# A change to a kernel

A Trainium2 kernel in Tile for eight cores. Each change is traced through the code before it is run; then its result is given, and at the end why.

## The inputs

From the reference program:

~~~python
kernel_name = 'mk_macaron_d1_jaxref_r4_376ae8'
~~~

The reference program's inputs, by name, type and shape, before any split over the cores:

~~~text
L0_attn_x: bfloat16 [4, 2048, 256]
L0_attn_Wk: bfloat16 [256, 256]
L0_attn_Wv: bfloat16 [256, 256]
L0_attn_Wr: bfloat16 [256, 256]
L0_attn_Wo: bfloat16 [256, 256]
L0_attn_time_decay: bfloat16 [256]
L0_attn_time_first: bfloat16 [256]
L0_attn_mixer_scale: bfloat16 [256]
L0_attn_Wfc: bfloat16 [1024, 256]
L0_attn_Wmlp: bfloat16 [256, 1024]
L0_attn_mlp_scale: bfloat16 [256]
L0_ffn_Wq: bfloat16 [256, 256]
L0_ffn_bq: bfloat16 [256]
L0_ffn_Wk: bfloat16 [256, 256]
L0_ffn_bk: bfloat16 [256]
L0_ffn_Wv: bfloat16 [256, 256]
L0_ffn_bv: bfloat16 [256]
L0_ffn_Wp: bfloat16 [256, 256]
L0_ffn_bp: bfloat16 [256]
L0_ffn_Wr: bfloat16 [15, 256]
L0_ffn_br: bfloat16 [15]
L0_ffn_Ws: bfloat16 [2, 256]
L0_ffn_bs: bfloat16 [2]
L0_ffn_temperature: bfloat16 [16, 1, 1]
L0_ffn_query_embedding: bfloat16 [16, 1, 16]
~~~

## The kernel

This version passes the check below. Parts that the changes do not touch are left out, as marked.

~~~python
import contextlib
import numpy as np
import concourse.bass as bass
from concourse import mybir
F32 = mybir.dt.float32
BF = mybir.dt.bfloat16
AF = mybir.ActivationFunctionType
OP = mybir.AluOpType
AX = mybir.AxisListType
ET = mybir.EngineType
GRP = [list(range(8))]
EPS = 1e-5
RMS_EPS = 1e-6
NB = 4
W = 256
LAT = 180.0
class Chain:
    def __init__(self, prio, gen=None):
        self.prio, self.gen, self.t, self.last, self.req = prio, gen, 0.0, "DVE", ("dve", 0)
class Sched:
    def __init__(self):
        self.clk = {"PE": 0.0, "ACT": 0.0, "DVE": 0.0}
        self.misc_q, self.lock, self.cur, self.gens = [0.0], None, Chain(0), []
        self.cols = 0.0
    def add(self, e, cost):
        c = self.cur
        start = max(self.clk[e], c.t + (LAT if c.last != e else (0.0 if e == "PE" else 50.0)))
        self.clk[e] = c.t = start + cost
        c.last = e
    def spawn(self, prio, gen, t=None):
        c = Chain(prio, gen)
        c.t = self.cur.t if t is None else t
        self.gens.append(c)
        self.gens.sort(key=lambda g: g.prio)
    def hold(self):
        self.lock = self.cur
    def free(self):
        self.misc_q, self.lock = [self.cur.t], None
# ... lines 39 to 52 left out
        old, self.cur = self.cur, c
# ... lines 54 to 63 left out
        self.cur = old
    def can(self, c, limit):
        t = self.start(c)
        if t is None:
            return False
        k = c.req[0]
        if k == "until":
            return True
        if k == "pe":
            return t + c.req[1] <= limit
        if k == "act":
            return t <= self.clk["ACT"] + 100
        return t <= max(self.clk["DVE"], self.clk["ACT"] - 700) + 100
    def fill(self, limit):
        go = True
        while go:
            go = False
            for c in list(self.gens):
                if self.can(c, limit):
                    self.step(c)
                    go = True
                    break
    def force(self):
        best = None
        for c in self.gens:
            t = self.start(c)
            if t is not None:
                t += 300.0 * min(c.prio, 10)
                if best is None or t < best[0]:
                    best = (t, c)
        assert best is not None, [(c.prio, c.req) for c in self.gens]
        self.step(best[1])
class Eng:
    def __init__(self, eng, name, st):
        self._e, self._n, self._st = eng, name, st
# ... lines 99 to 125 left out
def input_shard_spec():
    return {"L0_attn_x": (("core_a", "core_b"), None, None)}
def kernel(tc, ins, outs):
    nc = tc.nc
    out = outs[0]
    st = Sched()
    V, S, G, T = Eng(nc.vector, "DVE", st), Eng(nc.scalar, "ACT", st), nc.gpsimd, Eng(nc.tensor, "PE", st)
# ... lines 133 to 142 left out
    with es:
# ... lines 144 to 146 left out
        wk = es.enter_context(tc.sbuf_pool(name="wk", bufs=1))
        sm = es.enter_context(tc.sbuf_pool(name="sm", bufs=3))
        ptp = es.enter_context(tc.sbuf_pool(name="ptp", bufs=5))
        xch = es.enter_context(tc.sbuf_pool(name="xch", bufs=1))
# ... lines 151 to 153 left out
        def misc(shape, dt=F32):
            return pm.tile(shape, dt, name="misc", tag="misc")
        identb = cst.tile([128, 128], BF, name="identb")
        nc.gpsimd.dma_start(out=identb[:], in_=ident_d[:, :])
        x_sb = [act.tile([128, 4, 256], BF, name=f"x_{b}") for b in range(NB)]
        def load_x(b, s):
            start = b * 512 + (par * 256 if s == 0 else (256 - par * 256))
            nc.sync.dma_start(
                out=x_sb[b][:, 2 * s:2 * s + 2, :],
                in_=x_in[0, bass.ds(start, 256), :].rearrange("(t p) d -> p t d", p=128),
            )
        def load_w(key, rows, cols, eng):
            p = min(128, rows)
            t = nat.tile([p, (rows + 127) // 128, cols], BF, name=f"n_{key}")
            eng.dma_start(out=t[:], in_=ins[key][:, :].rearrange("(c p) d -> p c d", p=p))
            return t
        def bcast(key, n, ap=None):
            t = cst.tile([128, n], BF, name=f"b_{key}")
            src = ap if ap is not None else ins[key][:]
            nc.gpsimd.dma_start(out=t[:], in_=src.partition_broadcast(128))
            return t
# ... lines 175 to 186 left out
        zT1 = [act.tile([128, 2, 512], BF, name=f"zT1_{b}") for b in range(NB)]
        qpad = act.tile([128, 2, 4, 4, 32], BF, name="qpad")
        V.memset(qpad[:], 0.0)
        wqT = cst.tile([128, 2, 256], BF, name="wqT")
        wvT = cst.tile([128, 2, 256], BF, name="wvT")
        wkT = cst.tile([128, 2, 256], BF, name="wkT")
        wp_n = load_w("L0_ffn_Wp", 256, 256, nc.sync)
        g_n = nat.tile([17, 1, 256], BF, name="g_n")
# ... lines 195 to 204 left out
        def new_kv(nm):
            o = KV()
            o.nm = nm
            o.kT = [[act.tile([128, 512], BF, name=f"kT{nm}_{g}_{b}") for b in range(NB)] for g in range(2)]
            o.v = [act.tile([128, 4, 16, 17], BF, name=f"v{nm}_{b}") for b in range(NB)]
            for b in range(NB):
                G.memset(o.v[b][:, :, :, 16:17], 1.0)
            o.qT = [None] * NB
            o.mT = [None] * NB
            return o
        kv1 = new_kv("a")
        kv2 = new_kv("b")
        bg_ = cst.tile([128, 17], BF, name="bg")
# ... lines 218 to 220 left out
        bph = cst.tile([128, 256], F32, name="bph")
        G.tensor_scalar(bph[:], bp_b[:], 0.5, 0.0, OP.mult, OP.add)
        def chan(key, nm):
            t = cst.tile([128, 2], BF, name=nm + "_h")
            nc.gpsimd.dma_start(out=t[:], in_=ins[key][:].rearrange("(c p) -> p c", p=128))
            return t
# ... lines 227 to 230 left out
        parf = cst.tile([128, 1], F32, name="parf")
        nc.sync.dma_start(out=parf[:], in_=par_d[bass.ds(pid, 1), :].rearrange("o p -> p o"))
        iot = cst.tile([128, W], F32, name="iot")
        iot_d = nc.inline_tensor(np.arange(W, dtype=np.float32)[None, :], name="iota_c")
        nc.gpsimd.dma_start(out=iot[:], in_=iot_d[0, :].partition_broadcast(128))
        part = [act.tile([128, 2, 2, 8, 17], F32, name=f"part{b}") for b in range(NB)]
        okt = cst.tile([128, 2, 8], F32, name="okt")
        G.memset(okt[:], 1.0)
        etd = cst.tile([128, 2], F32, name="etd")
        ew = cst.tile([128, 2], F32, name="ew")
        dec = cst.tile([128, 2], F32, name="dec")
        eu = cst.tile([128, 2], F32, name="eu")
        ewp = cst.tile([128, 2, W], F32, name="ewp")
        sp = cst.tile([128, 16], F32, name="sp")
        qesp = cst.tile([128, 2, 16, 16], F32, name="qesp")
        es.enter_context(tc.manual_schedule(engines={ET.PE, ET.Activation, ET.DVE}))
        done = set()
        A, D = ("act", 0), ("dve", 0)
        def P(c=430, dep=None):
            c = c * 0.62
            return ("pe", c) if dep is None else ("pe", c, dep)
        def now():
            return st.cur.t
        def until(*keys):
            return ("until", lambda: all(k in done for k in keys))
        def acquire(k):
            return ("until", lambda: k not in held)
        held = set()
        one1 = cst.tile([1, 128], BF, name="one1")
        V.memset(one1[:], 1.0)
        mhalf = cst.tile([128, 4], F32, name="mhalf")
        G.memset(mhalf[:], -0.5)
        ones = cst.tile([128, 128], BF, name="ones")
        G.memset(ones[:], 1.0)
        onec = cst.tile([128, 1], BF, name="onec")
        G.memset(onec[:], 1.0)
        def rsqrt_act(dst):
            S.activation(dst, dst, AF.Ln)
            S.activation(dst, dst, AF.Exp, scale=-0.5)
        def rsqrt_pool(dst, add):
            n = 1
            for d in dst.shape[1:]:
                n *= d
            if add:
                G.tensor_scalar(dst, dst, add, None, OP.add)
            nh = mhalf[:, 0:n] if len(dst.shape) == 2 else mhalf[:, 0:n].rearrange("p (a b) -> p a b", b=dst.shape[2])
            G.tensor_tensor(dst, dst, nh, OP.pow)
            st.cur.t, st.cur.last = st.cur.t + LAT + 165 * n + 100, "POOL"
        def stats(xt, ts, nm="b"):
            bs = sm.tile([128, 4, 6], F32, name="bst", tag="bst")
            mv = sm.tile([128, 4, 2], F32, name="bmv", tag="bmv" + nm)
            for t in ts:
                V.bn_stats(bs[:, t, :], xt[:, t, :])
            for t in ts:
                V.bn_aggr(mv[:, t, :], bs[:, t, :])
            return mv
        def apply_ln(xt, dst, mv, rs, ts):
            for t in ts:
                V.tensor_scalar(dst[:, t, :], xt[:, t, :], mv[:, t, 0:1], rs[:, t:t + 1], OP.subtract, OP.mult)
        def two(first, second, dep=None):
            yield P(430, dep)
            st.hold()
            first()
            yield P(430)
            second()
        def transp(src, dst, ts):
            n = len(ts)
            pt = misc([128, 2, n, 128], BF)
            for c in range(2):
                for i, t in enumerate(ts):
                    T.transpose(pt[:, c, i, :], src[:, t, c * 128:(c + 1) * 128], identb[:])
            V.tensor_copy(dst, pt[:].rearrange("p c t q -> p c (t q)"))
            st.free()
        def transp4(src, dst):
            pt = misc([128, 2, 4, 128], BF)
            for c in range(2):
                for t in range(4):
                    T.transpose(pt[:, c, t, :], src[:, t, c * 128:(c + 1) * 128], identb[:])
                if c == 0:
                    st.hold()
                    yield P()
            V.tensor_copy(dst, pt[:].rearrange("p c t q -> p c (t q)"))
            st.free()
        def k_mm(p, g, zT, c, lo, hi):
            T.matmul(p[:, lo:hi], lhsT=wkT[:, c, 128 * g:128 * g + 128], rhs=zT[:, c, lo:hi], start=(c == 0), stop=(c == 1))
        def k_proj(kv, b, g, zT, dep):
            yield P(430, dep)
            st.hold()
            p = misc([128, 512])
            k_mm(p, g, zT, 0, 0, 512)
            yield P()
            k_mm(p, g, zT, 1, 0, 512)
            V.tensor_copy(kv.kT[g][b][:], p[:])
            st.free()
            done.add((kv.nm, "k", b, g, 0))
            done.add((kv.nm, "k", b, g, 1))
        def v_proj(kv, b, t2, zT, dep=None):
# ... lines 328 to 344 left out
        def kv_steps(kv, b, zT, dep):
            yield from k_proj(kv, b, 0, zT, dep)
            yield from v_proj(kv, b, 0, zT, dep)
            yield from v_proj(kv, b, 1, zT, dep)
            yield from k_proj(kv, b, 1, zT, dep)
        def q_transp(dst, src):
            p = misc([128, 4, W], BF)
            for g in range(4):
                for t in range(2):
                    T.transpose(p[:, g, t * 128:(t + 1) * 128], src[:, t, g].rearrange("p j d -> p (j d)"), identb[:])
                if g == 1:
                    st.hold()
                    yield P()
            V.tensor_copy(dst, p[:])
            st.free()
        def put_q(qf):
            for e in range(2):
                V.tensor_tensor(
                    qpad[:].rearrange("p t (g e) j d -> p (t g) e j d", e=2)[:, :, e, :, 16 * e:16 * e + 16],
                    qf[:].rearrange("p t (g j e d) -> p (t g) j e d", j=4, e=2, d=16)[:, :, :, e, :],
                    qesp[:].rearrange("p t (g j e) d -> p (t g) j e d", j=4, e=2)[:, :, :, e, :], OP.add,
                )
        def q_steps(kv, b, zT, safe=False):
# ... lines 368 to 371 left out
            qf = wk.tile([128, 2, 256], F32, name="qf", tag="qf")
# ... lines 373 to 380 left out
            sq = wk.tile([128, 2, 256], F32, name="sq", tag="sq")
            V.tensor_tensor(sq[:], qf[:], qf[:], OP.mult)
            ss = sm.tile([128, 32], F32, name="ss", tag="ss")
# ... lines 384 to 397 left out
            kv.qT[b] = act.tile([128, 4, W], BF, name=f"qT{kv.nm}_{b}", tag=f"qT{b}")
            yield from q_transp(kv.qT[b][:], qpad)
            if safe:
                yield until(*[(kv.nm, "k", bb, g, s) for bb in range(NB) for g in range(2) for s in range(2)])
                mx = sm.tile([128, 2, 16, NB], F32, name="mx", tag="mx", bufs=1)
                for h in range(16):
                    g, j, e = h // 8, h % 8 // 2, h % 2
                    for t in range(2):
                        for bb in range(NB):
                            yield P()
                            p = misc([128, 512])
                            T.matmul(
                                p[:], lhsT=kv.qT[b][32 * j:32 * j + 32, 2 * g + e, t * 128:(t + 1) * 128],
                                rhs=kv.kT[g][bb][32 * j:32 * j + 32, :], start=True, stop=True,
                            )
                            V.tensor_reduce(mx[:, t, h, bb:bb + 1], p[:], axis=AX.X, op=OP.max)
                            st.free()
                yield D
                mr = sm.tile([128, 2, 16], F32, name="mr", tag="mr", bufs=1)
                V.tensor_reduce(mr[:], mx[:], axis=AX.X, op=OP.max)
                mpad = wk.tile([128, 2, 4, 4, 32], BF, name="mpad", tag="sq")
                V.memset(mpad[:], 0.0)
# ... lines 420 to 426 left out
                kv.mT[b] = wk.tile([128, 4, W], BF, name=f"mT{b}", tag=("x10", "x11", "y0", "y1")[b])
                yield from q_transp(kv.mT[b][:], mpad)
            held.discard("q")
            done.add((kv.nm, "q", b))
        def wtrans(nat_t, dst, o0, ic, n, p=128):
            pt = misc([128, n, p], BF)
            for o in range(n):
                T.transpose(pt[:, o, :], nat_t[:, o0 + o, ic * 128:(ic + 1) * 128], identb[0:p, 0:p])
            V.tensor_copy(dst, pt[:])
            st.free()
        def wtrans256(nat_t, dst4):
            pt = misc([128, 2, 2, 128], BF)
            for ic in range(2):
                for o in range(2):
                    T.transpose(pt[:, ic, o, :], nat_t[:, o, ic * 128:(ic + 1) * 128], identb[:])
            V.tensor_copy(dst4, pt[:])
            st.free()
        def o4(t):
            return t[:].rearrange("p c (o q) -> p c o q", o=2)
        part_used = {}
        def normalize(hdst, G2, src):
            rc = sm.tile([128, 2, 8], F32, name="rc", tag="rc")
            V.reciprocal(rc[:], src[:, :, :, 16])
            V.tensor_tensor(okt[:], okt[:], src[:, :, :, 16], OP.max)
            for q in range(2):
                V.tensor_tensor(
                    hdst[:, q, G2 * 128:(G2 + 1) * 128].rearrange("p (j d) -> p j d", d=16), src[:, q, :, 0:16],
                    rc[:, q, :].unsqueeze(2).to_broadcast([128, 8, 16]), OP.mult,
                )
            V.tensor_tensor(okt[:], okt[:], rc[:], OP.max)
        hts = {}
        def job(kv, qb, blocks):
            lastj = blocks[-1] == NB - 1
            def on_group(G2, acc):
                k = (kv.nm, qb, G2)
                pa = part[qb][:, G2]
                if k in part_used:
                    V.tensor_tensor(pa, acc, pa, OP.add)
                else:
                    V.tensor_copy(pa, acc)
                part_used[k] = 1
                acc_t[0] = st.cur.t
                if lastj:
                    st.spawn(-1, finish(G2))
            def finish(G2):
                yield D
                if (kv.nm, qb) not in hts:
                    hts[kv.nm, qb] = act.tile([128, 2, 256], BF, name=f"h{kv.nm}{qb}", tag=f"h{qb}")
                normalize(hts[kv.nm, qb], G2, part[qb][:, G2])
                done.add(("h" + kv.nm, qb, G2))
            keys = [(b, t) for b in blocks for t in range(4)]
            for G2 in range(2):
                for kt, (b, t) in enumerate(keys):
                    for j in range(4):
                        yield (kv, qb, G2, b, t, j, kt == 0 and j == 0, kt == len(keys) - 1 and j == 3, on_group)
        att = Chain(0)
        def ensure(keys):
            for r in keys:
                guard = 0
                while r not in done:
                    st.force()
                    guard += 1
                    assert guard < 20000, r
        def emit_qk(ch, shift):
            for (kv, qb, G2, b, t, j, first, last, fn) in ch:
                ensure([(kv.nm, "q", qb), (kv.nm, "k", b, G2, t // 2)])
            att.t, att.last = max(att.t, st.clk["PE"]), "PE"
            sc = ps.tile([128, 3, 512], F32, name="sc", tag="sc")
            for i, (kv, qb, G2, b, t, j, first, last, fn) in enumerate(ch):
                nc.tensor.matmul(
                    sc[:, i, :], lhsT=kv.kT[G2][b][32 * j:32 * j + 32, t * 128:(t + 1) * 128],
                    rhs=kv.qT[qb][32 * j:32 * j + 32, 2 * G2:2 * G2 + 2, :].rearrange("p e q -> p (e q)"),
                    start=True, stop=not shift,
                )
                if shift:
                    nc.tensor.matmul(
                        sc[:, i, :], lhsT=ones[32 * j:32 * j + 1, :],
                        rhs=kv.mT[qb][32 * j:32 * j + 1, 2 * G2:2 * G2 + 2, :].rearrange("p e q -> p (e q)"),
                        start=False, stop=True,
                    )
            st.clk["PE"] = max(st.clk["PE"], st.clk["ACT"] + LAT) + 390
            return sc, st.clk["PE"]
        cur = [None]
        acc_t = [0.0]
        live = [False]
        def new_acc():
            cur[0] = pacc.tile([128, 512], F32, name="acc", tag="acc")
        def keep_warm(n, start=False):
            for i in range(n):
                nc.tensor.matmul(cur[0][:, 272:512], lhsT=identb[:], rhs=wqT[:].rearrange("p c d -> p (c d)")[:, 0:240], start=start and i == 0, stop=False, skip_group_check=True)
                st.clk["PE"] += 126
                st.cols += 240
        def emit_av(items):
            for i, pt, (kv, qb, G2, b, t, j, first, last, fn) in items:
                ensure([(kv.nm, "v", b, t // 2)])
                if first:
                    st.clk["PE"] = max(st.clk["PE"], acc_t[0] + LAT)
                    new_acc()
                acc = cur[0][:, 0:272].rearrange("p (q h d) -> p q h d", q=2, h=8)
                live[0] = not last
                for gg in range(2):
                    h = 2 * j + gg
                    for q in range(2):
                        nc.tensor.matmul(
                            acc[:, q, h, :], lhsT=pt[:, i, gg * W + q * 128:gg * W + (q + 1) * 128],
                            rhs=kv.v[b][:, t, 8 * G2 + h, :],
                            start=(first and gg == 0 and q == 0), stop=(last and gg == 1 and q == 1),
                            skip_group_check=True,
                        )
                st.clk["PE"] += 120
                if last:
                    old, st.cur = st.cur, att
                    att.t, att.last = st.clk["PE"], "PE"
                    fn(G2, acc)
                    st.cur = old
        def run_stream(items, shift=False):
            chs = [items[i:i + 3] for i in range(0, len(items), 3)]
            scs = {0: emit_qk(chs[0], shift)}
            if len(chs) > 1:
                scs[1] = emit_qk(chs[1], shift)
            todo = []
            if not shift:
                new_acc()
                keep_warm(8, True)
                live[0] = True
            due = 0.0
            for c in range(len(chs)):
                n = len(chs[c])
                pt = ptp.tile([128, 3, 512], BF, name="pt", tag="pt")
                sc, ready = scs.pop(c)
                nc.scalar.activation(pt[:, 0:n, :], sc[:, 0:n, :], AF.Exp)
                st.clk["ACT"] = max(st.clk["ACT"], ready + LAT) + 51 + 427 * n
                if c + 2 < len(chs):
                    scs[c + 2] = emit_qk(chs[c + 2], shift)
                todo += [(i, pt, it) for i, it in enumerate(chs[c])]
                cut = len(todo)
                for k in range(1, len(todo)):
                    if todo[k][2][6] and c + 1 < len(chs):
                        cut = k
                        break
                if todo[0][2][6] and len(todo) <= 6 and c + 1 < len(chs) and acc_t[0] + LAT > st.clk["PE"] + 50:
                    cut = 0
                emit_av(todo[:cut])
                todo = todo[cut:]
                st.cols = 0.0
                limit = st.clk["ACT"] + 1331 + SLACK
                st.fill(limit)
                due = min(2400.0, due + WARM + (1200 if c % 6 == 5 else 0) - st.cols)
                if ("kv2", NB - 1) not in done and not shift and live[0] and due > 0:
                    n = min(int(due / 240 + 0.5), int((limit - st.clk["PE"]) / 126) + (2 if due > 1300 else 0))
                    keep_warm(max(0, n))
                    due -= 240 * max(0, n)
                due = max(due, 0.0)
        SLACK = 450
        WARM = 760
        sp_t = sm.tile([128, 16], F32, name="tabs", bufs=1)
        bst = sm.tile([128, 4, 6], F32, name="bst_r", bufs=1)
        mv0 = sm.tile([128, 4, 2], F32, name="bmv_r", bufs=1)
        rs0 = sm.tile([128, 4], F32, name="lrs_r", bufs=1)
        z0 = wk.tile([128, 4, 256], BF, name="z", tag="z")
        xa = x_sb[0]
        ra = ps.tile([128, 3, 1024], BF, name="sc", tag="sc")
        def wbank(k, nat_t):
            v = ra[:, k, 0:512].rearrange("p (c o q) -> p c o q", c=2, o=2)
            for ic in range(2):
                for o in range(2):
                    T.transpose(v[:, ic, o, :], nat_t[:, o, ic * 128:(ic + 1) * 128], identb[:])
            return v
        def bn(ts):
            for t in ts:
                V.bn_stats(bst[:, t, :], xa[:, t, :])
            for t in ts:
                V.bn_aggr(mv0[:, t, :], bst[:, t, :])
            V.tensor_scalar(rs0[:, ts[0]:ts[0] + 2], mv0[:, ts[0]:ts[0] + 2, 1], EPS, None, OP.add)
# ... lines 601 to 617 left out
        qb0 = pacc.tile([128, 2, 256], F32, name="acc", tag="acc")
# ... lines 619 to 622 left out
        sq = wk.tile([128, 2, 256], F32, name="sq", tag="sq")
# ... lines 624 to 632 left out
        ss = sm.tile([128, 32], F32, name="ss", tag="ss")
# ... lines 634 to 643 left out
        qf = wk.tile([128, 2, 256], F32, name="qf", tag="qf")
# ... lines 645 to 648 left out
        def kbank(g):
            p = ps.tile([128, 3, 512], F32, name="sc", tag="sc")[:, 0, :]
            for c in range(2):
                k_mm(p, g, zT1[0], c, 0, 512)
            S.activation(kv1.kT[g][0][:], p, AF.Copy)
            done.add(("a", "k", 0, g, 0))
            done.add(("a", "k", 0, g, 1))
# ... lines 656 to 659 left out
        kv1.qT[0] = act.tile([128, 4, W], BF, name="qTa_0", tag="qT0")
        def qt_half(hf, bank, evac):
            for i in range(2):
                for t in range(2):
                    T.transpose(bank[:, i, t * 128:(t + 1) * 128], qpad[:, t, 2 * hf + i].rearrange("p j d -> p (j d)"), identb[:])
            evac(kv1.qT[0][:, 2 * hf:2 * hf + 2, :], bank[:])
        qt_half(0, pacc.tile([128, 2, W], BF, name="acc", tag="acc"), V.tensor_copy)
# ... lines 667 to 673 left out
        def ln_all():
            for b in range(1, NB):
# ... lines 676 to 678 left out
                rs = sm.tile([128, 4], F32, name="lrs", tag="lrsk")
# ... lines 680 to 682 left out
                z = wk.tile([128, 4, 256], BF, name="z", tag="z")
# ... lines 684 to 688 left out
        def kv1_block(b):
            yield until(("zT1", b), "blk0")
            yield from kv_steps(kv1, b, zT1[b], zt1_t[b])
        wpT = cst.tile([128, 2, 256], BF, name="wpT")
        wgT = cst.tile([128, 2, 17], BF, name="wgT")
        w2k = cst.tile([128, 2, 256], BF, name="w2k")
        w2v = cst.tile([128, 2, 256], BF, name="w2v")
        w2r = cst.tile([128, 2, 256], BF, name="w2r")
        w2o = cst.tile([128, 2, 256], BF, name="w2o")
        wfc = cst.tile([128, 2, 1024], BF, name="wfc")
        wml = cst.tile([128, 8, 256], BF, name="wml")
        ms = cst.tile([128, 2], F32, name="ms")
        mls = cst.tile([128, 2], F32, name="mls")
        netd = cst.tile([128, 2], F32, name="netd")
        def q1_block(b):
            yield until(("zT1", b))
            st.cur.t = zt1_t[b]
            yield from q_steps(kv1, b, zT1[b])
        def weights():
            yield until(*[("a", "k", b, 1, 1) for b in range(NB)])
            yield P(430)
            wtrans256(wp_n, o4(wpT))
            for ic in range(2):
                yield P(100)
                wtrans(g_n, wgT[:, ic, :].unsqueeze(1), 0, ic, 1, 17)
            yield A
            S.activation(etd[:], td_h[:], AF.Exp)
            S.activation(eu[:], tf_h[:], AF.Exp)
            yield D
            V.tensor_scalar(netd[:], etd[:], -1.0, None, OP.mult)
            V.tensor_copy(ms[:], ms_h[:])
            V.tensor_copy(mls[:], mls_h[:])
            for o in range(2):
                V.tensor_scalar(w2o_n[:, o, :], w2o_n[:, o, :], ms[:, o:o + 1], None, OP.mult)
            yield A
            S.activation(ew[:], etd[:], AF.Exp, scale=-1.0)
            S.activation(dec[:], etd[:], AF.Exp, scale=-float(W))
            for c in range(2):
                S.activation(ewp[:, c, :], iot[:], AF.Exp, scale=netd[:, c:c + 1])
            w_t = now()
            for n_, d in ((w2k_n, w2k), (w2v_n, w2v), (w2r_n, w2r), (w2o_n, w2o)):
                yield P(430, w_t)
                wtrans256(n_, o4(d))
            for ic in range(2):
                for hf in range(2):
                    yield P(430, w_t)
                    wtrans(wfc_n, wfc[:, ic, 512 * hf:512 * hf + 512].rearrange("p (o q) -> p o q", o=4), 4 * hf, ic, 4)
            yield D
            for o in range(2):
                V.tensor_scalar(wml_n[:, o, :], wml_n[:, o, :], mls[:, o:o + 1], None, OP.mult)
            for o in range(2):
                for hf in range(2):
                    yield P()
                    pt = misc([128, 4, 128], BF)
                    for i in range(4):
                        ic = 4 * hf + i
                        T.transpose(pt[:, i, :], wml_n[:, o, ic * 128:(ic + 1) * 128], identb[:])
                    V.tensor_copy(wml[:, 4 * hf:4 * hf + 4, o * 128:(o + 1) * 128], pt[:])
                    st.free()
            done.add("w")
        def ffn_post(hb, res, dst, nm):
            yield P(430)
            hT = wk.tile([128, 2, W], BF, name="hT", tag="hT" + nm)
            transp(hb, hT[:], range(2))
            yield P(60)
            gp = misc([128, 2, 17])
            for q in range(2):
                for c in range(2):
                    T.matmul(gp[:, q, :], lhsT=hT[:, c, q * 128:(q + 1) * 128], rhs=wgT[:, c, :], start=(c == 0), stop=(c == 1))
            lg = sm.tile([128, 2, 20], F32, name="lg", tag="lg" + nm, bufs=1)
            V.tensor_tensor(lg[:, :, 0:17], gp[:], bg_[:].unsqueeze(1).to_broadcast([128, 2, 17]), OP.add)
            st.free()
            top = sm.tile([128, 2, 8], F32, name="top", tag="top")
            for q in range(2):
                V.max(top[:, q, :], lg[:, q, 0:15])
            smx = sm.tile([128, 2, 1], F32, name="smx", tag="smx")
            V.tensor_tensor(smx[:], lg[:, :, 15:16], lg[:, :, 16:17], OP.max)
            V.tensor_tensor(lg[:, :, 17:20], top[:, :, 0:3], top[:, :, 0:1].to_broadcast([128, 2, 3]), OP.subtract)
            V.tensor_tensor(lg[:, :, 15:17], lg[:, :, 15:17], smx[:].to_broadcast([128, 2, 2]), OP.subtract)
            V.tensor_tensor(lg[:, :, 0:15], lg[:, :, 0:15], top[:, :, 0:1].to_broadcast([128, 2, 15]), OP.subtract)
            yield A
            S.activation(lg[:], lg[:], AF.Exp)
            yield D
            sums = sm.tile([128, 3, 2], F32, name="sums", tag="sums")
            V.tensor_reduce(sums[:, 0, :], lg[:, :, 0:15], axis=AX.X, op=OP.add)
            V.tensor_reduce(sums[:, 1, :], lg[:, :, 15:17], axis=AX.X, op=OP.add)
            V.tensor_reduce(sums[:, 2, :], lg[:, :, 17:20], axis=AX.X, op=OP.add)
            rc = sm.tile([128, 2, 2], F32, name="grc", tag="grc")
            V.reciprocal(rc[:], sums[:, 0:2, :])
            gt = sm.tile([128, 2], F32, name="gt", tag="gt")
            V.tensor_tensor(gt[:], sums[:, 2, :], rc[:, 0, :], OP.mult)
            V.scalar_tensor_tensor(gt[:], gt[:], 3.0, lg[:, :, 16], OP.mult, OP.mult)
            V.tensor_tensor(gt[:], gt[:], lg[:, :, 15], OP.add)
            V.tensor_tensor(gt[:], gt[:], rc[:, 1, :], OP.mult)
            yield P()
            st.hold()
            p = misc([128, 2, 256])
            for q in range(2):
                if q:
                    yield P()
                for c in range(2):
                    T.matmul(p[:, q, :], lhsT=hT[:, c, q * 128:(q + 1) * 128], rhs=wpT[:, c, :], start=(c == 0), stop=(c == 1))
            for q in range(2):
                V.scalar_tensor_tensor(dst[:, q, :], p[:, q, :], gt[:, q:q + 1], res[:, q, :], OP.mult, OP.add)
            st.free()
        def allgather(mine, every, pat, stream):
            with tc.collective(replica_groups=GRP, shared_outs=[every[:]], sems=1, stream=stream) as cc:
                (recv,) = cc.sems
                cc.remote_dma_broadcast_einops(every[:], mine, remote_sem=recv, repeat=pat)
                cc.wait_inc(recv, 16, acquire=[every[:]])
        chain = {"C": None}
        x2rs = {}
        def mid(b, safe=False):
            nb = str(b % 2)
            yield until(("ha", b, 0), ("ha", b, 1), "w")
            yield until(*([("mid", b - 2)] if b >= 2 else []))
            xr = wk.tile([128, 2, 256], F32, name="xr", tag="y" + nb)
            G.tensor_tensor(xr[:], x_sb[b][:, 0:2, :], bph[:].unsqueeze(1).to_broadcast([128, 2, 256]), OP.add)
            x1 = wk.tile([128, 2, 256], F32, name="x1", tag="x1" + nb)
            yield from ffn_post(hts["a", b], xr, x1, nb)
            mv = stats(x1, range(2), nb)
            rr = sm.tile([128, 2, 2], F32, name="rr", tag="rr")
# ... lines 811 to 814 left out
            nrm = wk.tile([128, 2, 256], BF, name="nrm", tag="nrm" + nb)
            y = wk.tile([128, 2, 256], F32, name="y", tag="y" + nb)
            for t in range(2):
                V.tensor_scalar(nrm[:, t, :], x1[:, t, :], mv[:, t, 0:1], rr[:, 1, t:t + 1], OP.subtract, OP.mult)
            yield P(430)
            nT = wk.tile([128, 2, W], BF, name="nT", tag="nT" + nb)
            transp(nrm, nT[:], range(2))
            n_t = now()
            def proj(w, dep):
                yield P(430, dep)
                st.hold()
                p = misc([128, 2, W])
                for c in range(2):
                    if c:
                        yield P()
                    for ic in range(2):
                        T.matmul(p[:, c, :], lhsT=w[:, ic, c * 128:(c + 1) * 128], rhs=nT[:, ic, :], start=(ic == 0), stop=(ic == 1))
                return p
            kS = wk.tile([128, 2, W], F32, name="kS", tag="kS" + nb)
            p = yield from proj(w2k, n_t)
            V.tensor_copy(kS[:], p[:])
            st.free()
            kvv = wk.tile([128, 2, W], F32, name="kvv", tag="kvv" + nb)
# ... lines 838 to 840 left out
            stt = wk.tile([128, 2, W + 1], F32, name="stt", tag="stt" + nb)
            E = sm.tile([128, 2], F32, name="E", tag="E")
# ... lines 843 to 846 left out
            Eg = xch.tile([128, 8, 2], F32, name=f"Eg{b}", tag=f"Eg{b}")
# ... lines 848 to 853 left out
            sg = wk.tile([128, 2, W], F32, name="sg", tag="kS" + nb)
# ... lines 855 to 865 left out
            Ep = sm.tile([128, 2], F32, name="Ep", tag="Ep")
            V.tensor_copy(Ep[:], Eg[:, bass.ds(peer, 1), :].rearrange("p o f -> p (o f)"))
            df = sm.tile([128, 2], F32, name="df", tag="df")
            V.tensor_tensor(df[:], Ep[:], E[:], OP.subtract)
            Ee = sm.tile([128, 2], F32, name="Ee", tag="Ee")
            V.scalar_tensor_tensor(Ee[:], df[:], parf[:, 0:1], E[:], OP.mult, OP.add)
            mids = sm.tile([128, 2], F32, name="mids", tag="mids")
            init = sm.tile([128, 2], F32, name="init", tag="init")
            C = chain["C"]
# ... lines 875 to 882 left out
            rw = wk.tile([128, 2, W], BF, name="rw", tag="rw" + nb)
# ... lines 884 to 886 left out
            nC = cst.tile([128, 2], F32, name=f"C{b}", tag=f"C{b}")
            Eo = sm.tile([128, 2], F32, name="Eo", tag="Eo")
# ... lines 889 to 904 left out
            r2 = sm.tile([128, 2], F32, name="r2", tag="r2")
# ... lines 906 to 909 left out
            n2 = wk.tile([128, 2, 256], BF, name="n2", tag="nrm" + nb)
# ... lines 911 to 913 left out
            n2T = wk.tile([128, 2, W], BF, name="n2T", tag="nT" + nb)
# ... lines 915 to 919 left out
            h2 = wk.tile([128, 8, W], BF, name="h2", tag="h2")
            for m2 in range(4):
# ... lines 922 to 930 left out
                hu = wk.tile([128, 2, W], BF, name="hu", tag="hu", bufs=2)
                V.tensor_copy(hu[:], p[:])
                st.free()
                hl = wk.tile([128, 2, W], BF, name="hl", tag="hl")
                V.scalar_tensor_tensor(hl[:], hu[:], 0.5, hu[:], OP.mult, OP.max)
                V.tensor_tensor(h2[:, 2 * m2:2 * m2 + 2, :], hl[:], hl[:], OP.mult)
            x2 = wk.tile([128, 2, 256], F32, name="x2", tag="kvv" + nb)
            h_t = now()
            for q in range(2):
                for hh in range(4):
                    yield P()
                    if q == 0 and hh == 0:
                        st.hold()
                        p = misc([128, 2, 256])
                    for m in range(2 * hh, 2 * hh + 2):
                        T.matmul(p[:, q, :], lhsT=h2[:, m, q * 128:(q + 1) * 128], rhs=wml[:, m, :], start=(m == 0), stop=(m == 7))
# ... lines 947 to 950 left out
            rs = sm.tile([128, 4], F32, name="lrs", tag="lrs")
            V.tensor_scalar(rs[:, 0:2], mv[:, 0:2, 1], EPS, None, OP.add)
            if b % 2 == 0:
                x2rs[b // 2] = nat.tile([128, 4, 256], F32, name=f"x2r{b}", tag=("n_L0_attn_Wfc", "n_L0_attn_Wmlp")[b // 2])
            x2r = x2rs[b // 2][:, 2 * (b % 2):2 * (b % 2) + 2, :]
            G.tensor_tensor(x2r, x2[:], bph[:].unsqueeze(1).to_broadcast([128, 2, 256]), OP.add)
            rsqrt_pool(rs[:, 0:2], 0.0)
            yield D
            z2 = wk.tile([128, 2, 256], BF, name="z2", tag="nrm" + nb)
            apply_ln(x2, z2, mv, rs, (0, 1))
            yield until(*([("kv2", b - 2)] if b >= 2 else []))
            yield P(430)
            zT = act.tile([128, 2, 512], BF, name=f"zT2_{b}", tag="zT2", bufs=2)
            transp(z2, zT[:, :, 0:W], range(2))
            zm = wk.tile([128, 2 * W], BF, name="zm", tag="zm" + nb)
            V.tensor_copy(zm[:].rearrange("p (c n) -> p c n", c=2), zT[:, :, 0:W])
            zg = xch.tile([128, 8, 2 * W], BF, name=f"zg{b}", tag="g", bufs=2)
            allgather(zm[:], zg, "R p f -> S p R f", "z")
            done.add(("mid", b))
            st.spawn((25, 35, 39, 49)[b], kv2_block(b, zT, zg, st.cur.t + 7000, safe))
        def kv2_block(b, zT, zg, tz, safe):
            if not safe:
                yield from q_steps(kv2, b, zT)
            st.cur.t = max(st.cur.t, tz)
            yield D
            V.tensor_copy(zT[:, :, W:2 * W], zg[:, bass.ds(peer, 1), :].rearrange("p o (c n) -> p (o c) n", c=2))
            yield from kv_steps(kv2, b, zT, now())
            done.add(("kv2", b))
            if safe:
                V.tensor_copy(zT1[b][:, :, 0:W], zT[:, :, 0:W])
        def post(b, final=False):
            yield until(("hb", b, 0), ("hb", b, 1))
            o = wk.tile([128, 514], BF, name="o", tag="o")
            x2r = x2rs[b // 2][:, 2 * (b % 2):2 * (b % 2) + 2, :]
            yield from ffn_post(hts["b", b], x2r, o[:, 0:512].rearrange("p (t d) -> p t d", t=2), "0")
            if final:
                okm = sm.tile([128, 1], F32, name="okm", bufs=1)
                V.tensor_reduce(okm[:], okt[:].rearrange("p a b -> p (a b)"), axis=AX.X, op=OP.max)
                V.tensor_scalar(o[:, 512:513], okm[:], 1e30, None, OP.is_le)
                V.memset(o[:, 513:514], 0.0)
            n = 514 if final else 512
            og = xch.tile([128, 8, n], BF, name=f"og{b}", tag="g", bufs=2)
            allgather(o[:, 0:n], og, "R p f -> S p R f", "o")
            for r in range(8):
                row = b * 512 + (r % 2) * 256
                nc.sync.dma_start(
                    out=out[r // 2, row:row + 256, :].rearrange("(t p) d -> p t d", p=128),
                    in_=og[:, r, 0:512].rearrange("p (t d) -> p t d", t=2),
                )
            if final:
                fin["og"] = og
        fin = {}
        def drain():
            while st.gens:
                st.force()
        st.spawn(1, ln_all())
        for b in range(1, NB):
            st.spawn(1 + b, kv1_block(b))
            st.spawn((0, 6, 15, 18)[b], q1_block(b))
        st.spawn(7, weights())
        for b in range(NB):
            st.spawn(10 + 10 * b, mid(b))
            st.spawn(60, post(b, b == NB - 1))
        items = []
        for bl in ([0], [1], [2], [3]):
            items += job(kv1, 0, bl)
        for qb in range(1, NB):
            items += job(kv1, qb, range(NB))
        for qb, bl in ((0, [0]), (1, [0]), (0, [1]), (1, [1]), (2, [0, 1]), (0, [2]), (1, [2]), (2, [2]), (3, [0, 1, 2]), (0, [3]), (1, [3]), (2, [3]), (3, [3])):
            items += job(kv2, qb, bl)
        run_stream(items)
        drain()
        og = fin["og"]
        okr = sm.tile([128, 1], F32, name="okr", bufs=1)
        V.tensor_reduce(okr[:], og[:, :, 512], axis=AX.X, op=OP.min)
        okb = sm.tile([128, 1], BF, name="okb", bufs=1)
        V.tensor_copy(okb[:], okr[:])
        pk = misc([1, 1])
        T.matmul(pk[:], lhsT=okb[:], rhs=onec[:], start=True, stop=True)
        bad = sm.tile([1, 1], mybir.dt.int32, name="bad", bufs=1)
        V.tensor_scalar(bad[:], pk[:], 127.5, None, OP.is_lt)
        st.free()
        rv = nc.values_load(bad[0:1, 0:1], min_val=0, max_val=1)
        with tc.If(rv != 0, preferred_fallthrough_block=False):
            keep = {k for k in done if k in ("w",) or k[0] in ("a", "zT1") and k[1] != "q"}
            done.clear()
            done.update(keep)
            part_used.clear()
            hts.clear()
            x2rs.clear()
            for b in range(NB):
                st.spawn(0, q_steps(kv1, b, zT1[b], True))
                drain()
            items = []
            for b in range(NB):
                items += job(kv1, b, range(NB))
            run_stream(items, True)
            for b in range(NB):
                st.spawn(0, mid(b, True))
                drain()
            for b in range(NB):
                st.spawn(0, q_steps(kv2, b, zT1[b], True))
                drain()
            items = []
            for b in range(NB):
                items += job(kv2, b, range(NB))
            run_stream(items, True)
            for b in range(NB):
                st.spawn(0, post(b))
                drain()
~~~

## The check

Each version is built for the chip and then run in the instruction-level simulator with its race detector on. The run must end, and the outputs must be finite and agree with the reference within bounds. A version can fail by a data race, a semaphore race, a deadlock, NaN or inf, wrong values, a read of memory that it has not written, or a refusal by the build. The simulator fills memory that was never written with NaN and refuses most reads of bytes that still belong to an earlier tile. Tile gives a tile its slot at its first write; tiles of one tag take their slots in the order in which the code first writes them, while other ready work may be reordered; a deadlock over slots is found when the kernel is built.

## Change 1, to the kernel above

~~~diff
--- before.py
+++ after.py
@@ -444,17 +444,34 @@
         def o4(t):
             return t[:].rearrange("p c (o q) -> p c o q", o=2)
         part_used = {}
-        def normalize(hdst, G2, src):
+        def normalize(hdst, G2, src, qs=(0, 1)):
+            a, z = qs[0], qs[-1] + 1
             rc = sm.tile([128, 2, 8], F32, name="rc", tag="rc")
-            V.reciprocal(rc[:], src[:, :, :, 16])
-            V.tensor_tensor(okt[:], okt[:], src[:, :, :, 16], OP.max)
-            for q in range(2):
+            V.reciprocal(rc[:, a:z], src[:, a:z, :, 16])
+            V.tensor_tensor(okt[:, a:z], okt[:, a:z], src[:, a:z, :, 16], OP.max)
+            for q in qs:
                 V.tensor_tensor(
                     hdst[:, q, G2 * 128:(G2 + 1) * 128].rearrange("p (j d) -> p j d", d=16), src[:, q, :, 0:16],
                     rc[:, q, :].unsqueeze(2).to_broadcast([128, 8, 16]), OP.mult,
                 )
-            V.tensor_tensor(okt[:], okt[:], rc[:], OP.max)
+            V.tensor_tensor(okt[:, a:z], okt[:, a:z], rc[:, a:z], OP.max)
         hts = {}
+        def half_job(kv, qb, b, hf):
+            def on_group(G2, acc):
+                pa = part[qb][:, G2, hf]
+                V.tensor_tensor(pa, acc[:, hf], pa, OP.add)
+                acc_t[0] = st.cur.t
+                st.spawn(-1, fin_half(G2))
+            def fin_half(G2):
+                yield D
+                if (kv.nm, qb) not in hts:
+                    hts[kv.nm, qb] = act.tile([128, 2, 256], BF, name=f"h{kv.nm}{qb}", tag=f"h{qb}")
+                normalize(hts[kv.nm, qb], G2, part[qb][:, G2], (hf,))
+                done.add(("h" + kv.nm, qb, G2, hf))
+            for G2 in range(2):
+                for t in range(4):
+                    for jp in range(2):
+                        yield (kv, qb, G2, b, t, (jp, hf), t == 0 and jp == 0, t == 3 and jp == 1, on_group)
         def job(kv, qb, blocks):
             lastj = blocks[-1] == NB - 1
             def on_group(G2, acc):
@@ -493,6 +510,15 @@
             att.t, att.last = max(att.t, st.clk["PE"]), "PE"
             sc = ps.tile([128, 3, 512], F32, name="sc", tag="sc")
             for i, (kv, qb, G2, b, t, j, first, last, fn) in enumerate(ch):
+                if isinstance(j, tuple):
+                    for s in range(2):
+                        o = 64 * j[0] + 32 * s
+                        nc.tensor.matmul(
+                            sc[:, i, 256 * s:256 * s + 256], lhsT=kv.kT[G2][b][o:o + 32, t * 128:(t + 1) * 128],
+                            rhs=kv.qT[qb][o:o + 32, 2 * G2:2 * G2 + 2, 128 * j[1]:128 * j[1] + 128],
+                            start=True, stop=True,
+                        )
+                    continue
                 nc.tensor.matmul(
                     sc[:, i, :], lhsT=kv.kT[G2][b][32 * j:32 * j + 32, t * 128:(t + 1) * 128],
                     rhs=kv.qT[qb][32 * j:32 * j + 32, 2 * G2:2 * G2 + 2, :].rearrange("p e q -> p (e q)"),
@@ -524,15 +550,15 @@
                     new_acc()
                 acc = cur[0][:, 0:272].rearrange("p (q h d) -> p q h d", q=2, h=8)
                 live[0] = not last
-                for gg in range(2):
-                    h = 2 * j + gg
-                    for q in range(2):
-                        nc.tensor.matmul(
-                            acc[:, q, h, :], lhsT=pt[:, i, gg * W + q * 128:gg * W + (q + 1) * 128],
-                            rhs=kv.v[b][:, t, 8 * G2 + h, :],
-                            start=(first and gg == 0 and q == 0), stop=(last and gg == 1 and q == 1),
-                            skip_group_check=True,
-                        )
+                if isinstance(j, tuple):
+                    dst = [(j[1], 4 * j[0] + u) for u in range(4)]
+                else:
+                    dst = [(u % 2, 2 * j + u // 2) for u in range(4)]
+                for u, (q, h) in enumerate(dst):
+                    nc.tensor.matmul(
+                        acc[:, q, h, :], lhsT=pt[:, i, 128 * u:128 * u + 128], rhs=kv.v[b][:, t, 8 * G2 + h, :],
+                        start=(first and u == 0), stop=(last and u == 3), skip_group_check=True,
+                    )
                 st.clk["PE"] += 120
                 if last:
                     old, st.cur = st.cur, att
@@ -746,49 +772,52 @@
                     V.tensor_copy(wml[:, 4 * hf:4 * hf + 4, o * 128:(o + 1) * 128], pt[:])
                     st.free()
             done.add("w")
-        def ffn_post(hb, res, dst, nm):
+        def ffn_post(hb, res, dst, nm, ts=(0, 1)):
+            n = len(ts)
             yield P(430)
             hT = wk.tile([128, 2, W], BF, name="hT", tag="hT" + nm)
-            transp(hb, hT[:], range(2))
+            transp(hb, hT[:, :, 0:128 * n], ts)
             yield P(60)
-            gp = misc([128, 2, 17])
-            for q in range(2):
+            gp = misc([128, n, 17])
+            for q in range(n):
                 for c in range(2):
                     T.matmul(gp[:, q, :], lhsT=hT[:, c, q * 128:(q + 1) * 128], rhs=wgT[:, c, :], start=(c == 0), stop=(c == 1))
-            lg = sm.tile([128, 2, 20], F32, name="lg", tag="lg" + nm, bufs=1)
-            V.tensor_tensor(lg[:, :, 0:17], gp[:], bg_[:].unsqueeze(1).to_broadcast([128, 2, 17]), OP.add)
+            lgt = sm.tile([128, 2, 20], F32, name="lg", tag="lg" + nm, bufs=1)
+            lg = lgt[:, 0:n, :]
+            V.tensor_tensor(lg[:, :, 0:17], gp[:], bg_[:].unsqueeze(1).to_broadcast([128, n, 17]), OP.add)
             st.free()
             top = sm.tile([128, 2, 8], F32, name="top", tag="top")
-            for q in range(2):
+            for q in range(n):
                 V.max(top[:, q, :], lg[:, q, 0:15])
             smx = sm.tile([128, 2, 1], F32, name="smx", tag="smx")
-            V.tensor_tensor(smx[:], lg[:, :, 15:16], lg[:, :, 16:17], OP.max)
-            V.tensor_tensor(lg[:, :, 17:20], top[:, :, 0:3], top[:, :, 0:1].to_broadcast([128, 2, 3]), OP.subtract)
-            V.tensor_tensor(lg[:, :, 15:17], lg[:, :, 15:17], smx[:].to_broadcast([128, 2, 2]), OP.subtract)
-            V.tensor_tensor(lg[:, :, 0:15], lg[:, :, 0:15], top[:, :, 0:1].to_broadcast([128, 2, 15]), OP.subtract)
+            V.tensor_tensor(smx[:, 0:n], lg[:, :, 15:16], lg[:, :, 16:17], OP.max)
+            V.tensor_tensor(lg[:, :, 17:20], top[:, 0:n, 0:3], top[:, 0:n, 0:1].to_broadcast([128, n, 3]), OP.subtract)
+            V.tensor_tensor(lg[:, :, 15:17], lg[:, :, 15:17], smx[:, 0:n].to_broadcast([128, n, 2]), OP.subtract)
+            V.tensor_tensor(lg[:, :, 0:15], lg[:, :, 0:15], top[:, 0:n, 0:1].to_broadcast([128, n, 15]), OP.subtract)
             yield A
-            S.activation(lg[:], lg[:], AF.Exp)
+            S.activation(lg, lg, AF.Exp)
             yield D
             sums = sm.tile([128, 3, 2], F32, name="sums", tag="sums")
-            V.tensor_reduce(sums[:, 0, :], lg[:, :, 0:15], axis=AX.X, op=OP.add)
-            V.tensor_reduce(sums[:, 1, :], lg[:, :, 15:17], axis=AX.X, op=OP.add)
-            V.tensor_reduce(sums[:, 2, :], lg[:, :, 17:20], axis=AX.X, op=OP.add)
+            V.tensor_reduce(sums[:, 0, 0:n], lg[:, :, 0:15], axis=AX.X, op=OP.add)
+            V.tensor_reduce(sums[:, 1, 0:n], lg[:, :, 15:17], axis=AX.X, op=OP.add)
+            V.tensor_reduce(sums[:, 2, 0:n], lg[:, :, 17:20], axis=AX.X, op=OP.add)
             rc = sm.tile([128, 2, 2], F32, name="grc", tag="grc")
-            V.reciprocal(rc[:], sums[:, 0:2, :])
-            gt = sm.tile([128, 2], F32, name="gt", tag="gt")
-            V.tensor_tensor(gt[:], sums[:, 2, :], rc[:, 0, :], OP.mult)
-            V.scalar_tensor_tensor(gt[:], gt[:], 3.0, lg[:, :, 16], OP.mult, OP.mult)
-            V.tensor_tensor(gt[:], gt[:], lg[:, :, 15], OP.add)
-            V.tensor_tensor(gt[:], gt[:], rc[:, 1, :], OP.mult)
+            V.reciprocal(rc[:, :, 0:n], sums[:, 0:2, 0:n])
+            gtt = sm.tile([128, 2], F32, name="gt", tag="gt")
+            gt = gtt[:, 0:n]
+            V.tensor_tensor(gt, sums[:, 2, 0:n], rc[:, 0, 0:n], OP.mult)
+            V.scalar_tensor_tensor(gt, gt, 3.0, lg[:, :, 16], OP.mult, OP.mult)
+            V.tensor_tensor(gt, gt, lg[:, :, 15], OP.add)
+            V.tensor_tensor(gt, gt, rc[:, 1, 0:n], OP.mult)
             yield P()
             st.hold()
-            p = misc([128, 2, 256])
-            for q in range(2):
+            p = misc([128, n, 256])
+            for q in range(n):
                 if q:
                     yield P()
                 for c in range(2):
                     T.matmul(p[:, q, :], lhsT=hT[:, c, q * 128:(q + 1) * 128], rhs=wpT[:, c, :], start=(c == 0), stop=(c == 1))
-            for q in range(2):
+            for q in range(n):
                 V.scalar_tensor_tensor(dst[:, q, :], p[:, q, :], gt[:, q:q + 1], res[:, q, :], OP.mult, OP.add)
             st.free()
         def allgather(mine, every, pat, stream):
@@ -978,26 +1007,36 @@
             done.add(("kv2", b))
             if safe:
                 V.tensor_copy(zT1[b][:, :, 0:W], zT[:, :, 0:W])
-        def post(b, final=False):
+        def post(b):
             yield until(("hb", b, 0), ("hb", b, 1))
-            o = wk.tile([128, 514], BF, name="o", tag="o")
+            o = wk.tile([128, 512], BF, name="o", tag="o")
             x2r = x2rs[b // 2][:, 2 * (b % 2):2 * (b % 2) + 2, :]
-            yield from ffn_post(hts["b", b], x2r, o[:, 0:512].rearrange("p (t d) -> p t d", t=2), "0")
-            if final:
-                okm = sm.tile([128, 1], F32, name="okm", bufs=1)
-                V.tensor_reduce(okm[:], okt[:].rearrange("p a b -> p (a b)"), axis=AX.X, op=OP.max)
-                V.tensor_scalar(o[:, 512:513], okm[:], 1e30, None, OP.is_le)
-                V.memset(o[:, 513:514], 0.0)
-            n = 514 if final else 512
-            og = xch.tile([128, 8, n], BF, name=f"og{b}", tag="g", bufs=2)
-            allgather(o[:, 0:n], og, "R p f -> S p R f", "o")
+            yield from ffn_post(hts["b", b], x2r, o[:].rearrange("p (t d) -> p t d", t=2), "0")
+            og = xch.tile([128, 8, 512], BF, name=f"og{b}", tag="g", bufs=2)
+            allgather(o[:], og, "R p f -> S p R f", "o")
             for r in range(8):
                 row = b * 512 + (r % 2) * 256
                 nc.sync.dma_start(
                     out=out[r // 2, row:row + 256, :].rearrange("(t p) d -> p t d", p=128),
-                    in_=og[:, r, 0:512].rearrange("p (t d) -> p t d", t=2),
+                    in_=og[:, r, :].rearrange("p (t d) -> p t d", t=2),
                 )
-            if final:
+        def post_half(b, hf):
+            yield until(("hb", b, 0, hf), ("hb", b, 1, hf))
+            n = 258 if hf else 256
+            o = wk.tile([128, n], BF, name="o", tag="o" if hf else "oh")
+            x2r = x2rs[b // 2][:, 2 * (b % 2) + hf:2 * (b % 2) + hf + 1, :]
+            yield from ffn_post(hts["b", b], x2r, o[:, 0:256].unsqueeze(1), "12"[hf], (hf,))
+            if hf:
+                okm = sm.tile([128, 1], F32, name="okm", bufs=1)
+                V.tensor_reduce(okm[:], okt[:].rearrange("p a b -> p (a b)"), axis=AX.X, op=OP.max)
+                V.tensor_scalar(o[:, 256:257], okm[:], 1e30, None, OP.is_le)
+                V.memset(o[:, 257:258], 0.0)
+            og = xch.tile([128, 8, n], BF, name=f"og{b}{hf}", tag="g", bufs=2)
+            allgather(o[:], og, "R p f -> S p R f", "o")
+            for r in range(8):
+                row = b * 512 + (r % 2) * 256 + hf * 128
+                nc.sync.dma_start(out=out[r // 2, row:row + 128, :], in_=og[:, r, 0:256])
+            if hf:
                 fin["og"] = og
         fin = {}
         def drain():
@@ -1010,19 +1049,24 @@
         st.spawn(7, weights())
         for b in range(NB):
             st.spawn(10 + 10 * b, mid(b))
-            st.spawn(60, post(b, b == NB - 1))
+            if b < NB - 1:
+                st.spawn(60, post(b))
+        for hf in range(2):
+            st.spawn(61, post_half(NB - 1, hf))
         items = []
         for bl in ([0], [1], [2], [3]):
             items += job(kv1, 0, bl)
         for qb in range(1, NB):
             items += job(kv1, qb, range(NB))
-        for qb, bl in ((0, [0]), (1, [0]), (0, [1]), (1, [1]), (2, [0, 1]), (0, [2]), (1, [2]), (2, [2]), (3, [0, 1, 2]), (0, [3]), (1, [3]), (2, [3]), (3, [3])):
+        for qb, bl in ((0, [0]), (1, [0]), (0, [1]), (1, [1]), (2, [0, 1]), (0, [2]), (1, [2]), (2, [2]), (3, [0, 1, 2]), (0, [3]), (1, [3]), (2, [3])):
             items += job(kv2, qb, bl)
+        for hf in range(2):
+            items += half_job(kv2, NB - 1, NB - 1, hf)
         run_stream(items)
         drain()
         og = fin["og"]
         okr = sm.tile([128, 1], F32, name="okr", bufs=1)
-        V.tensor_reduce(okr[:], og[:, :, 512], axis=AX.X, op=OP.min)
+        V.tensor_reduce(okr[:], og[:, :, 256], axis=AX.X, op=OP.min)
         okb = sm.tile([128, 1], BF, name="okb", bufs=1)
         V.tensor_copy(okb[:], okr[:])
         pk = misc([1, 1])
~~~

### Trace

**Step 1. The hunks in order.**
- `normalize` gains `qs` and slices `rc`, `okt` and `src` with `a:z`.
- `half_job` is new. It reads `acc[:, hf]`, adds into `part[qb][:, G2, hf]` and marks 4-tuple keys done.
- `emit_qk` gains a branch for a tuple `j`: two matmuls per item into `sc[:, i, 256 * s:256 * s + 256]`.
- `emit_av` is rewritten around `dst`, a list of four (q, h) pairs.
- `ffn_post` gains `ts`, with `n` columns of `gp`, `lg`, `top`, `sums`, `gt` and `p`.
- `post` loses `final`. `post_half` is new, with tags `o`/`oh`, `hT1`/`hT2`, `lg1`/`lg2`, and `g` of `xch`.
- The spawns and the item list split the last `job(kv2, 3, [3])` into two half jobs. The flag moves from column 512 to column 256.

**Step 2. `normalize` and `fin_half`.** For hf=0, `a, z` = 0, 1; for hf=1 they are 1, 2. `rc[:, a:z]` is [128,1,8] and `src[:, a:z, :, 16]` is [128,1,8]. The loop reads only `rc[:, q, :]` for q in `qs`, so the unwritten half of the fresh `rc` tile is never read. The last line reads `rc[:, a:z]`, also written. `okt` was filled with 1.0 by `G.memset`. Nothing unwritten is read here.

**Step 3. `half_job` indices.** `part` has shape [128,2,2,8,17], so `part[qb][:, G2, hf]` is [128,8,17]. `acc[:, hf]` of "p q h d" is [128,8,17]. Is `part[3]` written before the add? The item list still holds `(3, [0, 1, 2])`, whose `on_group` copies or adds both G2 halves earlier in the stream. Closed. The yields number 2·4·2 = 16 per half: first at t=0, jp=0, last at t=3, jp=1, so each group is 8 items.

**Step 4. Head mapping, by hand.** The tuple is (jp, hf). Item jp=0: s=0 gives o=0, j=0, e=0,1, in columns 0:128 and 128:256. s=1 gives o=32, j=1, in columns 256:384 and 384:512. In `emit_av`, u=0..3 reads `pt[:, i, 128u:128u+128]` and writes h = 4·0+u = 0,1,2,3. With h = 2j+e these are (0,0),(0,1),(1,0),(1,1), which matches. For jp=1, o=64 and 96, h=4..7. The query slice `128 * j[1]` picks half hf. For plain `j`, u gives (0,2j),(1,2j),(0,2j+1),(1,2j+1), and `pt` columns 128u equal `gg*W+q*128`, the old order. The arithmetic holds.

**Step 5. `acc` bits in a half group.** `start=(first and u == 0)` clears the whole bank's bits once. Later writes find clear bits and overwrite, then accumulate over t. `keep_warm` writes columns 272:512 without start. Only `acc[:, hf]` is read, and all eight heads of it are written by jp=0 and jp=1. No stale column reaches `part`.

**Step 6. PSUM banks of the new QK branch.** `sc` is [128, 3, 512] F32, so `sc[:, i, :]` is 512·4 = 2048 bytes: exactly one bank. What did each bank receive before? One item, one row strip `32 * j:32 * j + 32`; three neighbouring items of different j went to three banks. With `shift`, the second matmul uses rows `32 * j:32 * j + 1`, the same strip.

Now take i=0, jp=0. The matmul s=0 has operands on partitions 0:32 and writes bytes 0:1024 of bank i on all 128 output partitions. The matmul s=1 has operands on partitions 32:64 and writes bytes 1024:2048 of the same bank, same four quadrants. For jp=1 the strips are 64:96 and 96:128, again one bank. They are adjacent on the TensorE queue, with nothing between them.

Question: does queue order separate the writes? The Trainium skill's TensorE page states that the tile position follows the operands' start partitions, and that matmuls in distinct row groups run concurrently, about 4 ns apart at the start. Completion in program order does not keep their streaming writes apart: 256 columns each overlap for nearly the whole span. The skill's PSUM page states that different row tiles may not access one PSUM bank at the same time, that software must synchronise them, and that measured pairs in one bank × quadrant raise the collision error at four or more fp32 columns per matmul. Disjoint columns do not help, since the clash is by bank × quadrant.

Does Tile insert a wait? For two TensorE instructions in one tensor it leaves queue order only, which is enough except across row tiles of one tiling mode that write one bank × quadrant. Here both writes share one tile and one bank. `start=True, stop=True` adds no wait. This is an unordered pair of accesses to one bank, made by all 32 half items.

**Step 7. Values of that pair otherwise.** The second `start=True` clears bits, not data, and nothing accumulates there, so the first 256 columns would keep their numbers without the collision. The moving operand is [32, 2, 128] against an output of 256 columns: counts match and 256 ≤ 512. The printed lines do not show how the builder treats the unflattened shape.

**Step 8. `ffn_post` with n=1.** `transp(hb, hT[:, :, 0:128], (hf,))` builds `pt` [128,2,1,128] and copies [128,2,128]. `gp` and `p` read `hT[:, c, 0:128]`, written. `sums[:, 0:2, 0:n]` and `rc[:, :, 0:n]` cover only written columns. `dst` is `o[:, 0:256].unsqueeze(1)`, [128,1,256], and `x2r` is a one-row slice of [128,1,256]. All consistent; with n=2 the slices reduce to the old ones.

**Step 9. `post_half`, tags and rows.** For hf=1, `o` has 258 columns: 0:256 from `ffn_post`, 256 the flag, 257 zero, so the gather reads nothing unwritten. Rows: b=3, r=1, hf=1 give 1536+256+128 = 1920 to 2048, and the eight r cover the rest. `okr` reads `og[:, :, 256]` of the hf=1 tile, which `fin["og"]` holds. `hT1` and `lg1` were used by `mid(3)`, whose reads precede the kv2 block. Tag `g` has two slots, and its earlier tiles are released by DMAs that wait on no later tile. New memory is `hT2` 1 KiB, `oh` 512 bytes and `lg2` 160 bytes: small.

**Step 10. Stream chunking.** `sc` entries 0:n are fully written in mixed chunks too, because each half item fills all 512 columns before the `Exp` over `sc[:, 0:n, :]`. With groups of 8 and `len(todo) <= 6` for the hold, at most one later group start lies in `todo` before the cut. `start`, `step` and `__getattr__` are left out, so costing details are not judged.

**Step 11. Weighing.** Indices, heads, rows and tile lifetimes close. One fault stands: the adjacent matmuls of `for s in range(2)` with `o = 64 * j[0] + 32 * s` run on different row strips into one bank, with no ordering between them. It is met at the first half item, on every schedule, because the two instructions are consecutive. The forecast is a PSUM bank conflict reported as a race; the remaining doubt is whether the detector covers two writes of the same engine.

Verdict before the run: it fails with a data race (chance of passing: 17 in 100).

### Result

The version failed with a data race.

~~~text
concourse.bass_interp.WorkerRaceCondition: Worker process crashed during simulation: 1 (exit code 1), 2 (exit code 1), 3 (exit code 1), 4 (exit code 1), 5 (exit code 1), 6 (exit code 1), 7 (exit code 1), 8 (exit code 1)
Worker 1 raised bass_rust.PsumBankConflict: PSUM bank conflict (core 0): PE WRITE(sc_8638) and the earlier PE WRITE(sc_8638) both use PSUM bank 5, partitions 0-31, and nothing orders them: the earlier instruction is PE instruction #12194 and engine PE is only synchronized with PE instructions through #12118. PSUM collision: two Tensor Engine matmuls from different row tiles (stationary operands at SBUF partitions 0 and 32, tiling mode 32x128) write the same PSUM bank quadrant (partitions 0-127 and 0-127) without ordering. The PE array runs different row tiles of one tiling mode concurrently; o [cut]
Prior Instruction I-8641 :  PE Matmult out=[dt.float32@sc_8638_set+1024:[[1536, 128], [1, 256]]] in=[dt.bfloat16@qTb_3_7187_set:[[1024, 32], [256, 2], [1, 128]], dt.bfloat16@kTb_0_3_205_set:[[512, 32], [1, 128]]] start_tensor_calc=True stop_tensor_calc=True tile_size=(32, 128) tile_position=(0, 0) ldweights=False  layer=timed_kernel
Current Instruction I-8642 :  PE Matmult out=[dt.float32@sc_8638_set+1280:[[1536, 128], [1, 256]]] in=[dt.bfloat16@qTb_3_7187_set+32768:[[1024, 32], [256, 2], [1, 128]], dt.bfloat16@kTb_0_3_205_set+16384:[[512, 32], [1, 128]]] start_tensor_calc=True stop_tensor_calc=True tile_size=(32, 128) tile_position=(32, 0) ldweights=False  update:S[PE_88]+=16 layer=timed_kernel
Prior Instruction Traceback:
File "kernel.py", line 1065, in kernel
run_stream(items)
File "kernel.py", line 586, in run_stream
scs[c + 2] = emit_qk(chs[c + 2], shift)
File "kernel.py", line 516, in emit_qk
nc.tensor.matmul(
Cur
~~~

## Trying a fix

Step 6 found this fault: I-8641 and I-8642 are its s=0 and s=1 matmuls at row tiles 0 and 32, both writing bank 5. The repair gives each item one strip and fills its bank with two key tiles, keeping the query split.

~~~diff
--- before.py
+++ after.py
@@ -470,7 +470,7 @@
                 done.add(("h" + kv.nm, qb, G2, hf))
             for G2 in range(2):
-                for t in range(4):
-                    for jp in range(2):
-                        yield (kv, qb, G2, b, t, (jp, hf), t == 0 and jp == 0, t == 3 and jp == 1, on_group)
+                for t in (0, 2):
+                    for j in range(4):
+                        yield (kv, qb, G2, b, t, (j, hf), t == 0 and j == 0, t == 2 and j == 3, on_group)
         def job(kv, qb, blocks):
             lastj = blocks[-1] == NB - 1
@@ -513,7 +513,7 @@
                 if isinstance(j, tuple):
                     for s in range(2):
-                        o = 64 * j[0] + 32 * s
+                        o = 32 * j[0]
                         nc.tensor.matmul(
-                            sc[:, i, 256 * s:256 * s + 256], lhsT=kv.kT[G2][b][o:o + 32, t * 128:(t + 1) * 128],
+                            sc[:, i, 256 * s:256 * s + 256], lhsT=kv.kT[G2][b][o:o + 32, (t + s) * 128:(t + s + 1) * 128],
                             rhs=kv.qT[qb][o:o + 32, 2 * G2:2 * G2 + 2, 128 * j[1]:128 * j[1] + 128],
                             start=True, stop=True,
@@ -552,10 +552,10 @@
                 live[0] = not last
                 if isinstance(j, tuple):
-                    dst = [(j[1], 4 * j[0] + u) for u in range(4)]
+                    dst = [(j[1], 2 * j[0] + u % 2, t + u // 2) for u in range(4)]
                 else:
-                    dst = [(u % 2, 2 * j + u // 2) for u in range(4)]
-                for u, (q, h) in enumerate(dst):
+                    dst = [(u % 2, 2 * j + u // 2, t) for u in range(4)]
+                for u, (q, h, tt) in enumerate(dst):
                     nc.tensor.matmul(
-                        acc[:, q, h, :], lhsT=pt[:, i, 128 * u:128 * u + 128], rhs=kv.v[b][:, t, 8 * G2 + h, :],
+                        acc[:, q, h, :], lhsT=pt[:, i, 128 * u:128 * u + 128], rhs=kv.v[b][:, tt, 8 * G2 + h, :],
                         start=(first and u == 0), stop=(last and u == 3), skip_group_check=True,
                     )
~~~

Both writes to a bank now come from one row strip, where queue order is enough. Each half still has 16 items in groups of 8, and every head meets all four key tiles. Keys t and t+1 share t // 2, so the ensured k and v entries cover both. No memory is added. The remaining risk is a fault in the split exchange or the tail, which the first run never reached. Chance of passing: 85 in 100.

The patched version passed the check.

The run confirms that the patched version passes the whole check, values, split exchange and tail included; it was not run on a chip. The patch cures the fault: both writes to a bank now come from one row strip, and no wait is added. It gives up the concurrent running of two row strips within one item, and keeps the split by query half.

## Why change 1 failed

The deciding rule is on the Trainium skill's PSUM page: different row tiles must not write one bank × quadrant unordered. For writes of one tiling mode to one bank × quadrant, queue order is enough only within one row tile. Before the change each item kept one strip to its own bank, so adjacent matmuls of different strips never met in one.

A chip would be harmed too: the skill reports measured error 1004 at four or more fp32 columns per matmul.

The trace in hindsight. The forecast was right, and step 6 decided it; its count of 32 half items holds (16 per half, two halves). Step 9's wording on tag `g` is too wide: the `og` tiles of blocks 0 to 2 are released by output DMAs, but the `zg` tiles by the `V.tensor_copy` in `kv2_block`; nothing turned on it. Step 11's doubt, whether the detector covers two writes of one engine, is settled: it does. Step 7's doubt over the unflattened moving operand is settled as well, since the simulator received it as `[256, 2], [1, 128]`, and the patched version passed with the same form. Step 10 left `start`, `step` and `__getattr__` unjudged, and nothing rested on them. The heads, rows and tile lifetimes that the trace had closed showed no further fault in the patched version.

To carry over. When a change packs two matmuls into one PSUM bank, compare the start partitions of their operands: different row strips of one tiling mode over the same quadrants need a wait, an explicit drain or separate banks, even with disjoint columns and consecutive issue.
